# A change to a kernel

A Trainium2 kernel in Tile. Each change is traced through the code before it is run; then its result is given, and at the end why.

## The inputs

The reference program's inputs, by name, type and shape:

~~~text
L0_attn_hidden_states: float32 [8, 512, 256]
L0_attn_attention_mask: float32 [4, 256]
L0_attn_rel_embeddings: float32 [128, 256]
L0_attn_Wq: float32 [256, 256]
L0_attn_bq: float32 [256]
L0_attn_Wk: float32 [256, 256]
L0_attn_bk: float32 [256]
L0_attn_Wv: float32 [256, 256]
L0_attn_bv: float32 [256]
L0_attn_Wo: float32 [256, 256]
L0_attn_bo: float32 [256]
L0_attn_ln_scale: float32 [256]
L0_attn_ln_bias: float32 [256]
L0_ffn_W1: float32 [1024, 256]
L0_ffn_b1: float32 [1024]
L0_ffn_W2: float32 [256, 1024]
L0_ffn_b2: float32 [256]
L0_ffn_scale: float32 []
L1_attn_Wqkv: float32 [768, 256]
L1_attn_bqkv: float32 [768]
L1_attn_Wproj: float32 [256, 256]
L1_attn_bproj: float32 [256]
L1_ffn_router_weight: float32 [32, 256]
L1_ffn_router_bias: float32 [32]
L1_ffn_gate_w: float32 [32, 128, 256]
L1_ffn_up_w: float32 [32, 128, 256]
L1_ffn_down_w: float32 [32, 256, 128]
L1_ffn_shared_gate_w: float32 [256, 256]
L1_ffn_shared_up_w: float32 [256, 256]
L1_ffn_shared_down_w: float32 [256, 256]
~~~

## The kernel

This version passes the check below. Parts that the changes do not touch are left out, as marked.

~~~python
from collections import deque
from contextlib import ExitStack
from functools import partial
import numpy as np
import concourse.bass as bass
import concourse.tile as tile
from concourse import mybir
from concourse._compat import with_exitstack
from concourse.masks import make_identity
F32 = mybir.dt.float32
I32 = mybir.dt.int32
U32 = mybir.dt.uint32
# ... lines 13 to 15 left out
PSUM = bass.MemoryType.PSUM
DRAM = bass.MemoryType.DRAM
P = 128
B, S, H = 8, 512, 256
NT = S // P
NK = H // P
NH, HD = 16, 16
# ... lines 23 to 31 left out
NE = 32
TOPK = 4
# ... lines 34 to 37 left out
NS = NTOK * TOPK // P + NE
TILES = 8
ROW = 264
def _batch_norm_stats(nc, pool, tiles, eps, mhalf):
    n = len(tiles)
    mv = pool.tile([P, n, 2], F32, tag=f"mv{n}", name="mv")
    for i, t in enumerate(tiles):
# ... lines 45 to 58 left out
        on = self.pattern[self.n % len(self.pattern)]
        self.n += 1
        if on == "a":
            self.nc.scalar.copy(out, in_)
        else:
            self.nc.vector.tensor_copy(out, in_)
def _transpose_rows(nc, psum, evac, outT, tiles, ident):
    n = len(tiles)
    for k in range(NK):
        pt = psum.tile([P, S], F32, tag="misc", name="pt")
        for i, t in enumerate(tiles):
            nc.tensor.transpose(pt[:, i * P : (i + 1) * P], t[:, k * P : (k + 1) * P], ident)
        evac(outT[:, k, :], pt[:, : n * P])
def _l0_attention(nc, tc, a, x, ident, mhalf, carry, prefetch):
    with ExitStack() as ctx:
        pool = lambda name, bufs, **kw: ctx.enter_context(tc.tile_pool(name=name, bufs=bufs, **kw))
        wp = pool("a_w", 1)
        dram = pool("a_dram", 1, space=DRAM)
        ps_a = pool("a_psa", 2, space=PSUM)
        ps_s = pool("a_pss", 2, space=PSUM)
        ps_t = pool("a_pst", 2, space=PSUM)
        ps_c = pool("a_psc", 1, space=PSUM)
        ps_m = pool("a_psm", 1, space=PSUM)
        evac = _Evacuate(nc)
        wqk = carry.tile([P, 2, NK, NH, 32], F32, tag="w1", name="wqk")
        wq, wk = wqk[:, 0], wqk[:, 1]
        wv = wp.tile([P, NK, H], F32, tag="wv", name="wv")
        wo = carry.tile([P, NC, H], F32, tag="wo", name="wo")
        posw = carry.tile([P, 2, NG, W], F32, tag="w2", name="pos")
        posc, posp = posw[:, 0], posw[:, 1]
        bias = wp.tile([P, 4, NG], F32, tag="bias", name="bias")
        xns = [carry.tile([P, NT, H], F32, tag=f"xn{n}", name=f"xn{n}") for n in range(3)]
        xnT = carry.tile([P, NK, S], F32, tag="xnT0", name="xnT")
        def load(b):
            nc.sync.dma_start(x[b], a["x"][b].rearrange("(t p) c -> p t c", p=P))
        def misc(name):
            if now < 0:
                return ps_t.tile([P, S], F32, tag="pst", name=name)
            return ps_m.tile([P, S], F32, tag="misc", name=name)
        def busy(n, w):
            idle = misc("idle")
            for _ in range(n):
                nc.tensor.matmul(idle, w[:, :P], w[:, :S], start=True, stop=True)
        def turn(b, k):
            pt = misc("pt")
            for t in range(NT):
                nc.tensor.transpose(pt[:, t * P : (t + 1) * P], xns[b % 3][:, t, k * P : (k + 1) * P], ident)
            evac(xnT[:, k, :], pt)
        now = -1
        shift = [dram.tile([4 * P, 2 * W], F32, tag=f"shift{n}", name=f"shift{n}") for n in range(NSHIFT)]
        sm, rows = {}, {}
        vs = [wp.tile([P, NT, 2, NH // 2, 2 * HD], F32, tag=f"v{n}", name=f"v{n}") for n in range(2)]
        winc, cleared = [None] * (2 * NT), list(vs)
        for p in range(2):
            for i, width in ((0, S + 2 * P), (1, S + 3 * P)):
                w = wp.tile([P, 2, width], F32, tag=f"winc{i}{p}", name="winc")
                cleared.append(w)
                winc[2 * i + p], winc[2 * (NT - 1 - i) + p] = w[:, :, :S], w[:, :, width - S :]
        def values(b, t):
            pv = misc("pv")
            for k in range(NK):
                nc.tensor.matmul(
                    pv[:, :H], xnT[:, k, t * P : (t + 1) * P], wv[:, k, :], start=k == 0, stop=k == NK - 1
                )
            by_head = lambda w: w.rearrange("p (h d) -> p h d", d=HD)
            for o in range(2):
                s = slice(o * H // 2, (o + 1) * H // 2)
                nc.vector.tensor_tensor(
                    vs[b % 2][:, t, o, :, HD * o : HD * o + HD], by_head(pv[:, s]), by_head(rows["bv"][:, s]), ALU.add
                )
# ... lines 129 to 144 stand in the diff
                for m in (n, n + 1):
                    nc.scalar.activation(sm[b, g][m], pqs[n], AF.Identity, bias=bias[:, m, g : g + 1], scale=scale)
            return [partial(half, wq, 0, -SCALE), partial(half, wk, 2, 1.0)]
        first = projection(0, 0)
        with tc.tile_pool(name="a_pos", bufs=1) as pp:
            b_rows = {n: pp.tile([P, NH, 32], F32, tag=n, name=n) for n in ("bq", "bk")}
            relT = pp.tile([P, NK, P], F32, tag="relT", name="relT")
            oh = pp.tile([P, 2, W], F32, tag="oh", name="oh")
            tail = pp.tile([P, 2], F32, tag="tail", name="tail")
            nc.sync.dma_start(wk.rearrange("p k h e -> p k (h e)"), a["wk_pad"].rearrange("(k p) m -> p k m", p=P))
            nc.sync.dma_start(relT, a["relT"].rearrange("(k p) m -> p k m", p=P))
            nc.scalar.dma_start(b_rows["bk"].rearrange("p h e -> p (h e)"), a["bk_pad"].partition_broadcast(P))
            nc.sync.dma_start(wq.rearrange("p k h e -> p k (h e)"), a["wq_pad"].rearrange("(k p) m -> p k m", p=P))
            nc.scalar.dma_start(b_rows["bq"].rearrange("p h e -> p (h e)"), a["bq_pad"].partition_broadcast(P))
            nc.sync.dma_start(oh, a["onehot"].rearrange("t p w -> p t w"))
            nc.scalar.dma_start(tail, a["tail"])
            nc.sync.dma_start(wv, a["wv"].rearrange("(k p) m -> p k m", p=P))
            for name in ("bv", "bo", "ln_scale", "ln_bias"):
                rows[name] = (wp if name == "bv" else carry).tile([P, H], F32, tag=name, name=name)
            nc.sync.dma_start(rows["bv"], a["bv"].partition_broadcast(P))
            aside = wp.tile([P, 2, P], F32, tag="aside", name="aside")
            nc.sync.dma_start(aside[:, 0, :], a["later"])
            nc.sync.dma_start(aside[:, 1, :], a["earlier"])
            zeros = pp.tile([P, 8 * W], F32, tag="zeros", name="zeros")
            nc.gpsimd.memset(zeros, 0.0)
            for d in shift:
                nc.sync.dma_start(d.rearrange("(p q) w -> p (q w)", p=P), zeros)
            nc.sync.dma_start(wo, a["wo_rows"].rearrange("(g p) m -> p g m", p=P))
            for name in ("bo", "ln_scale", "ln_bias"):
                nc.sync.dma_start(rows[name], a[name].partition_broadcast(P))
            for b in range(1, 5):
                load(b)
            def normalized(pool, b):
                stats = []
                def measure(t):
                    stats.append(_batch_norm_stats(nc, pool, [x[b][:, i, :] for i in (t, t + 1)], 1e-5, mhalf))
                def norm(t):
                    for i in range(2):
                        _normalize(nc, xns[b % 3][:, t + i, :], x[b][:, t + i, :], *stats[t // 2], i)
                return [partial(f, t) for f in (measure, norm) for t in (0, 2)]
            ready = normalized(pp, 0)
            measure, norm = ready[:2], ready[2:]
            def position_keys(lhsT, out):
                ps = misc("pk_ps")
                keys = ps[:, :H].rearrange("p (h d) -> p h d", d=HD)
                for k in range(NK):
                    nc.tensor.matmul(keys, lhsT(k), wk[:, k, :, :HD], start=k == 0, stop=k == NK - 1)
                nc.vector.tensor_tensor(
                    out, keys, b_rows["bk"][:, :, :HD], ALU.add
                )
            pk = pp.tile([P, NH, 32], F32, tag="pk", name="pk")
            ends = []
            def products():
                for (w, name), e0 in (((wq, "bq"), HD), ((wk, "bk"), HD + 2)):
                    for n, f in enumerate(ends):
                        e = e0 + n
                        for part in (w[:, 0], w[:, 1], b_rows[name]):
                            prod = pp.tile([P, NH, HD], F32, tag="prod", name="prod", bufs=4)
                            nc.gpsimd.tensor_tensor(prod, part[:, :, :HD], f, ALU.mult)
                            nc.vector.tensor_reduce(
                                part[:, :, e : e + 1].rearrange("p h e -> p (h e)"), prod, AX.X, ALU.add
                            )
                            yield
            pb = ps_m.tile([P, S], F32, tag="misc", name="pb")
            def bias_columns(n, name, e):
                row = pp.tile([P, NH, 32], F32, tag=f"row{n}", name=f"row{n}")
                nc.scalar.copy(row, b_rows[name])
                nc.gpsimd.memset(row[:, :, e : e + 1], 1.0)
                for g in range(NG):
                    c = NG * n + g
                    nc.tensor.matmul(
                        pb[:, c : c + 1],
                        row[:, 4 * g : 4 * g + 4, :].rearrange("p h e -> p (h e)"),
                        ident[:, 0:1],
                        start=True,
                        stop=True,
                    )
            with tc.manual_schedule():
                nc.vector.memset(pk, 0.0)
                for w in cleared[:3]:
                    nc.vector.memset(w, 0.0)
                busy(3, zeros)
                measure[0]()
                for n, c in enumerate((P - 1, 0)):
                    f = pp.tile([P, NH, HD], F32, tag=f"end{n}", name=f"end{n}")
                    position_keys(lambda k: relT[:, k, c : c + 1].to_broadcast([P, P]), f)
                    ends.append(f)
                position_keys(lambda k: relT[:, k, :], pk[:, :, :HD])
                some = products()
                next(some)
                norm[0]()
                next(some)
                measure[1]()
                next(some)
                norm[1]()
                for g in range(NG):
                    for t, dst in ((0, posc), (1, posp)):
                        pe = ps_a.tile([P, S], F32, tag="psa", name="pe")
                        nc.tensor.matmul(
                            pe[:, :W], pk[:, 4 * g : 4 * g + 4, :].rearrange("p h e -> p (h e)"), oh[:, t, :], start=True, stop=True
                        )
                        nc.scalar.mul(dst[:, g, :], pe[:, :W], (1.0, -SCALE)[t])
                for t, dst in ((0, posc), (1, posp)):
                    nc.vector.tensor_copy(
                        dst[:, :, W - 1], tail[:, t : t + 1].to_broadcast([P, NG])
                    )
                for _ in range(3):
                    next(some)
                turn(0, 0)
                turn(0, 1)
                values(0, 0)
                values(0, 1)
                bias_columns(0, "bq", HD + 2)
                bias_columns(1, "bq", HD + 3)
                for _ in some:
# ... lines 260 to 269 stand in the diff
                for w in cleared[3:]:
                    nc.vector.memset(w, 0.0)
        sb = pool("a_sb", 2)
        ctx_ps = ps_c.tile([P, S], F32, tag="ctx", name="ctx_ps")
        def near(i):
            lo, hi = max(0, i - 1), min(NT, i + 2)
            return lo, hi, (lo - i + 1) * P, (hi - i + 1) * P
        steps = [(b, g, i, p) for b in range(B) for g in range(NG) for i in range(NT) for p in range(2)]
        wins, totals = {}, {}
        reads, adds = [], []
# ... lines 280 to 289 stand in the diff
            b, g, i, p = steps[u]
            s = sm[b, g]
            pas = [ps_a.tile([P, S], F32, tag="psa", name="pa") for j in range(2)]
            for t, (src, pos) in enumerate(((s[0], posc), (s[2], posp))):
                for pa, rs in zip(pas, heads(p)):
                    nc.tensor.matmul(
                        pa[:, t * W : (t + 1) * W], src[rs, i * P : (i + 1) * P], pos[rs, g, :], start=True, stop=True
                    )
                if t == 0 and between is not None:
                    between()
            st = sb.tile([P, 4, W], F32, tag="strip", name="strip", bufs=3)
            for j in range(2):
                nc.scalar.copy(st[:, 2 * j : 2 * j + 2, :].rearrange("p t w -> p (t w)"), pas[j])
            own = sb.tile([P, 2, 2, P], F32, tag="own", name="own", bufs=3)
            nc.gpsimd.tensor_tensor(
                own,
                aside.unsqueeze(2).to_broadcast([P, 2, 2, P]),
                st[:, :, W - 1 : W].rearrange("p (j t) o -> p t j o", t=2).to_broadcast([P, 2, 2, P]),
                ALU.mult,
            )
            d = shift[u % NSHIFT]
            nc.sync.dma_start(
                bass.AP(d.tensor, d.offset + P + 1, [[2 * W, P], [2 * W * P, 4], [1, W - 1]]), st[:, :, : W - 1]
            )
            wc = winc[u % (2 * NT)]
            wk_ = sb.tile([P, 2, WIN], F32, tag="winp", name="winp", bufs=8)
            def read():
                lo, hi, c0, c1 = near(i)
                for t, dst in ((1, wk_[:, :, c0:c1]), (0, wc[:, :, lo * P : hi * P])):
                    nc.sync.dma_start(
                        dst,
                        bass.AP(
                            d.tensor,
                            d.offset + t * 2 * W * P + P + c0,
                            [[2 * W - 1, P], [4 * W * P, 2], [1, c1 - c0]],
                        ),
                    )
            def add():
                for t, dst in ((1, wk_[:, :, P : 2 * P]), (0, wc[:, :, i * P : (i + 1) * P])):
                    nc.gpsimd.tensor_tensor(dst, dst, own[:, t], ALU.add)
            reads.append(read)
            adds.append(add)
            if len(reads) > 1:
                reads.pop(0)()
            if len(adds) > 2:
                adds.pop(0)()
            wins[u] = wc, wk_
        def products(n):
# ... lines 338 to 365 stand in the diff
            low = sb.tile([P, 1], F32, tag="low", name="low", bufs=6)
            nc.vector.tensor_tensor_reduce(e, sc, wins[n][0][:, j, :], 1.0, -LOW, ALU.add, ALU.min, low)
            r = 2 * p + j
            r = 2 * r + g % 2
            nc.scalar.activation(e, e, AF.Exp, bias=low, scale=-1.0, accum_out=totals[b, g // 2][:, i, r : r + 1])
            return e
        def turned(es):
            banks = [ps_t.tile([P, S], F32, tag="pst", name="et_ps") for _ in range(2)]
            for j, e in enumerate(es):
                for m in range(NT):
                    for f, bank in enumerate(banks):
                        rs, c = slice(64 * f, 64 * f + 64), (j * NT + m) * 64
                        nc.tensor.transpose(bank[:, c : c + 64], e[rs, m * P : (m + 1) * P], ident[rs, rs])
            et = sb.tile([P, 2, 2, NT, 64], F32, tag="et", name="et", bufs=4)
            for f, bank in enumerate(banks):
                nc.vector.tensor_copy(et[:, f].rearrange("p j m q -> p (j m q)"), bank)
            return [et[:, :, j] for j in range(2)]
        def weigh(n, ets, part):
            b, g, i, _ = steps[n]
            odd = g % 2 == 1
            for m in range(2 * part, 2 * part + 2):
                for r, et in enumerate(ets):
                    nc.tensor.matmul(
                        ctx_ps[32 * r : 32 * r + 32, i * P : (i + 1) * P],
                        vs[b % 2][:, m, g % 2, g // 2 * 4 + r, :],
                        et[:, :, m, :],
                        start=m == 0 and i == 0 and not odd,
                        stop=m == NT - 1 and odd,
                        skip_group_check=True,
                    )
            if part == 0 or i < NT - 1 or not odd:
                return
            c = carry.tile([P, S], F32, tag="cn", name="cn", bufs=2)
            nc.scalar.copy(c, ctx_ps)
            rec = sb.tile([P, NT, 8], F32, tag="rec", name="rec")
            nc.vector.reciprocal(rec, totals.pop((b, g // 2)))
            wide = sb.tile([P, NT, P], F32, tag="wide", name="wide", bufs=1)
            nc.gpsimd.tensor_copy(
                wide.rearrange("p i (r e) -> p i r e", e=HD), rec.unsqueeze(3).to_broadcast([P, NT, 8, HD])
            )
            quotients[b].append(partial(divide, b, c, wide))
        def divide(b, c, wide):
            spread = ps_m.tile([P, S], F32, tag="misc", name="spread")
            for i in range(NT):
                nc.tensor.transpose(spread[:, i * P : (i + 1) * P], wide[:, i, :], ident)
            nc.vector.tensor_tensor(c, c, spread, ALU.mult)
            cns[b].append(c)
        def finish(b):
            xn = xns[b % 3]
            stats = []
            def out(t, bank, pool):
                po = bank("po")
                for g in range(NC):
                    nc.tensor.matmul(
                        po[:, :H], cns[b][g][:, t * P : (t + 1) * P], wo[:, g, :], start=g == 0, stop=g == NC - 1
                    )
                nc.vector.tensor_tensor(xn[:, t, :], xn[:, t, :], po[:, :H], ALU.add)
                nc.gpsimd.tensor_tensor(xn[:, t, :], xn[:, t, :], rows["bo"], ALU.add)
            def measure(t, bank, pool):
                stats.append(_batch_norm_stats(nc, pool, [xn[:, i, :] for i in (t, t + 1)], 1e-7, mhalf))
            def norm(first, bank, pool):
                for t in (first, first + 1):
                    _normalize(nc, xn[:, t, :], xn[:, t, :], *stats[first // 2], t - first)
                    nc.gpsimd.tensor_tensor(xn[:, t, :], xn[:, t, :], rows["ln_scale"], ALU.mult)
                    nc.gpsimd.tensor_tensor(xn[:, t, :], xn[:, t, :], rows["ln_bias"], ALU.add)
                    nc.gpsimd.tensor_tensor(x[b][:, t, :], x[b][:, t, :], xn[:, t, :], ALU.add)
            return [*[partial(out, t) for t in range(NT)], *[partial(f, t) for f in (measure, norm) for t in (0, 2)]]
        plan, quotients = {}, {b: deque() for b in range(B)}
        def slot(steps, fs):
            for n, f in zip(steps, fs):
                plan.setdefault(n, []).append(f)
# ... lines 437 to 456 stand in the diff
                    load(3 + u)
                if u < AHEAD - 1:
                    busy(1, posc[:, 0:2].rearrange("p g w -> p (g w)"))
            es, ets = None, deque()
            for now in range(len(steps) + 3):
                n = now
                if n < len(steps):
                    b, g, i, p = steps[n]
                    if (i, p) == (0, 0):
                        if g % 2 == 0:
                            totals[b, g // 2] = sb.tile([P, NT, 8], F32, tag="totals", name="totals", bufs=2)
                    scs, parts = products(n)
                    parts.pop(0)()
                    more = parts.pop() if parts else None
                    if n + AHEAD < len(steps):
                        strips(n + AHEAD, more)
                    else:
                        if more is not None:
                            more()
# ... lines 476 to 485 stand in the diff
                    es = new
                if n % 2 and len(ets) >= 4:
                    four = [ets.popleft() for _ in range(4)]
                    weigh(n - 3, four, 0)
                elif n % 2 == 0 and n >= 4:
                    weigh(n - 4, four, 1)
                for f in plan.pop(n, ()):
                    f()
                for f in prefetch.get(n - len(steps), ()):
                    f(misc, sb)
            for n in sorted(plan):
                for f in plan[n]:
                    f()
    return rest
class _FFN:
    def __init__(self, nc, tc, a, x, ident, mhalf, carry, dram, rows):
        self.nc, self.tc, self.a, self.x, self.ident, self.mhalf = nc, tc, a, x, ident, mhalf
        self.carry, self.rows = carry, rows
        self.evac = _Evacuate(nc)
        self.b1 = carry.tile([P, NF], F32, tag="b1", name="b1")
        self.b2 = carry.tile([P, H], F32, tag="b2", name="b2")
        self.scale = carry.tile([P, 1], F32, tag="scale", name="scale")
        self.token_rows = [dram.tile([16, H], F32, tag=f"token_rows{n}", name=f"token_rows{n}") for n in range(2)]
        self.xn, self.xnT, self.stats, self.w = {}, {}, {}, {}
    def constants(self, *_):
        nc, a = self.nc, self.a
        nc.sync.dma_start(self.b1, a["b1_col"])
        nc.sync.dma_start(self.b2, a["b2"].partition_broadcast(P))
        nc.sync.dma_start(self.scale, a["lora_scale"].partition_broadcast(P))
    def load(self, *_):
        nc, a = self.nc, self.a
        self.w1 = self.carry.tile([P, NK, FF], F32, tag="w1", name="w1")
        nc.sync.dma_start(self.w1, a["w1T"].rearrange("(k p) m -> p k m", p=P))
    def load2(self, *_):
        nc, a = self.nc, self.a
        self.w2 = self.carry.tile([P, NF, H], F32, tag="w2", name="w2")
        nc.sync.dma_start(self.w2, a["w2T"].rearrange("(k p) m -> p k m", p=P))
    def prefetch(self):
        return {
            -200: [self.constants],
            -12: [self.load],
            -8: [partial(self.measure, 0)],
            -6: [partial(self.norm, 0)],
            -5: [partial(self.turn, 0, 0)],
            -4: [partial(self.turn, 0, 1)],
            -3: [self.spread_first],
            0: [self.load2],
        }
    def measure(self, b, bank, pool):
        self.stats[b] = _batch_norm_stats(
            self.nc, pool, [self.x[b][:, t, :] for t in range(NT)], 1e-5, self.mhalf
        )
    def norm(self, b, bank, pool):
        nc = self.nc
        xn = self.xn[b] = (pool if b else self.carry).tile([P, NT, H], F32, tag="xn" if b else "xn0", name="xn")
        for t in range(NT):
            _normalize(nc, xn[:, t, :], self.x[b][:, t, :], *self.stats[b], t)
            if t == 0:
                nc.sync.dma_start(self.token_rows[b % 2], xn[1:17, 0, :])
    def even_rows(self, b, half, pool, tag):
        even = pool.tile([P, 4, H], F32, tag=tag, name="even")
        rows = self.token_rows[b % 2].rearrange("(i two) c -> two i c", two=2)[0]
        self.nc.sync.dma_start(even, rows[4 * half : 4 * half + 4].partition_broadcast(P))
        return even
    def spread_first(self, *_):
        self.first = self.even_rows(0, 0, self.carry, "xn2")
    def spread(self, b, pool):
        even = [self.even_rows(b, 0, pool, "even0") if b else self.first, self.even_rows(b, 1, pool, "even1")]
        w1 = pool.tile([P, NK, FF], F32, tag="w1b", name="w1b")
        w2 = pool.tile([P, NF, H], F32, tag="w2b", name="w2b")
        self.w[b] = even, w1, w2
    def turn(self, b, k, bank, pool):
        nc = self.nc
        if k == 0:
            self.xnT[b] = (pool if b else self.carry).tile([P, NK, S], F32, tag="xnT" if b else "xnT0", name="xnT")
        xnT = self.xnT[b]
        pt = bank("pt")
        for t in range(NT):
            nc.tensor.transpose(pt[:, t * P : (t + 1) * P], self.xn[b][:, t, k * P : (k + 1) * P], self.ident)
        self.evac(xnT[:, k, :], pt)
        if k == NK - 1:
            self.odd = self.carry.tile([P, NK, 8], F32, tag="odd", name="odd", bufs=2)
            nc.vector.tensor_scalar(self.odd, xnT[:, :, 2:17:2], self.scale, None, ALU.mult)
    def fold(self, b, n):
        nc = self.nc
        even, w1, w2 = self.w[b]
        for i in range(4):
            if n < 2:
                cols = slice(i * H, (i + 1) * H)
# ... lines 575 to 587 left out
    def run(self, rest, after):
        nc, tc, x, rows = self.nc, self.tc, self.x, self.rows
        with ExitStack() as ctx:
# ... lines 591 to 597 left out
            def bank(name):
                return ps_m.tile([P, S], F32, tag="misc", name=name)
            empty = wp.tile([P, ROW], F32, tag="empty", name="empty")
            spare = wp.tile([P, NS], I32, tag="spare", name="spare")
            def hidden(b, f):
                ph = ps_h.tile([P, S], F32, tag="psh", name="ph")
                for k in range(NK):
                    nc.tensor.matmul(
                        ph, self.w[b][1][:, k, f * P : (f + 1) * P], self.xnT[b][:, k, :], start=k == 0, stop=k == NK - 1
# ... lines 607 to 615 left out
            def fill(n):
                part = slice(n * NS // B, (n + 1) * NS // B)
                to = rows.rearrange("(s p) c -> p s c", p=P)[:, part]
                filled.append(nc.sync.dma_start(to, empty.unsqueeze(1).to_broadcast([P, NS // B, ROW])))
            def number():
                with nc.allow_non_contiguous_dma(reason="a column of rows"):
                    filled.append(
# ... lines 623 to 626 left out
            with tc.manual_schedule():
# ... lines 628 to 632 left out
                for b in range(B):
                    hT = sb.tile([P, NF, S], F32, tag="hT", name="hT")
                    for f in range(NF):
                        hidden(b, f)
                        if rest:
                            rest.pop(0)(bank, sb)
# ... lines 639 to 651 left out
                        if f == 0:
                            self.measure(b + 1, bank, sb)
                        elif f == 2:
                            self.norm(b + 1, bank, sb)
# ... lines 656 to 659 left out
                        elif f in (4, 5):
                            self.turn(b + 1, f - 4, bank, sb)
# ... lines 662 to 671 left out
class _L1Inputs:
# ... lines 673 to 694 left out
    def norm(self, u):
        rstd, shift = self.stats.pop(u)
        xl = self.xl[u] = self.wp.tile([P, NT, H], F32, tag="xl", name="xl")
        for t, rows in enumerate(_halves(self.x, u)):
# ... lines 699 to 701 left out
class _Recorded:
    def __init__(self, engine):
        self.engine, self.last = engine, None
    def __getattr__(self, name):
        def call(*args, **kw):
            self.last = getattr(self.engine, name)(*args, **kw)
            return self.last
        return call
def _l1(nc, tc, a, x, out, ident, mhalf, rows, results, filled, inputs, early):
    U = B
    seen = lambda u: 4 if u % 4 < 2 else 8
    with ExitStack() as ctx:
# ... lines 714 to 716 left out
        sb = routing.enter_context(tc.tile_pool(name="m_sb", bufs=2, side="right"))
# ... lines 718 to 726 left out
        for half in range(2):
            s = slice(half * P, (half + 1) * P)
# ... lines 729 to 734 left out
            shared.append((gate, up, down))
# ... lines 736 to 744 left out
        rb, before, earlier, pages = (consts[n] for n in ("router_bias", "before", "earlier", "pages"))
# ... lines 746 to 759 left out
        def after(ins, others):
            info = mybir.DependencyInfo(mybir.DependencyClass.Sync, mybir.DependencyReason.DATA)
            for o in others:
                tc.add_manual_dep(ins.ins, o.ins.name, info, reason="rows of DRAM")
        def scatter(group, to, index, source, last):
            ins = nc.gpsimd.indirect_dma_start(
                to, bass.IndirectOffsetOnAxis(ap=index, axis=0), source, None, bounds_check=last
            )
            tc.declare_no_dep(ins.ins, group=group, reason="rows are distinct")
            tc.add_to_no_dep_group(group, ins.ins)
            if group == "results":
                tc.declare_no_dep(ins.ins, group="gathers", reason="rows gathered are finished")
            if group == "rows":
                after(ins, filled)
            scattered[group].append(ins)
            return ins
        waiting = deque()
        def pace(free=False):
            for _ in range(min(2, len(waiting))):
                ins = waiting.popleft()()
                if not free:
                    after(ins, [vec.last])
        def busy(n, behind=()):
            idle = quick("idle")
            for _ in range(n):
                ins = nc.tensor.matmul(idle, inputs.wqkv[:, 0, :P], inputs.wqkv[:, 1, :S], start=True, stop=True)
                if behind:
                    after(ins, behind)
# ... lines 788 to 793 left out
        prods, sums, sc, softs, values, turned = {}, {}, {}, {}, {}, {}
# ... lines 795 to 802 left out
        def turn1(u, c):
# ... lines 804 to 806 left out
            for t in range(NT):
                nc.tensor.transpose(pt[:, t * P : (t + 1) * P], inputs.xl[u][:, t, c * P : (c + 1) * P], ident)
            nc.scalar.copy(xlT[u][:, c, :], pt)
        def project(u, c):
            to, tag, bufs = ((q, "q", 3), (k, "k", 6))[c // NK]
            if c % NK == 0:
                to[u] = ap.tile([P, NK, S], F32, tag=tag, name=tag, bufs=bufs)
            pq = quick("pq")
            for i in range(NK):
                nc.tensor.matmul(
                    pq, inputs.wqkv[:, i, c * P : (c + 1) * P], xlT[u][:, i, :], start=i == 0, stop=i == NK - 1
                )
            nc.scalar.activation(to[u][:, c % NK, :], pq, AF.Identity, bias=inputs.bcol[:, c : c + 1])
# ... lines 820 to 843 left out
        def summed(u, g):
            ps = quick("ps")
            for c in range(NK):
                for j in range(4):
                    nc.tensor.matmul(
# ... lines 849 to 853 left out
                        skip_group_check=True,
# ... lines 855 to 857 left out
        def scored(u, g):
            if g == 0:
                sc[u] = ap.tile([P, 8, NT * NH], F32, tag="sc", name="sc")
            pt = quick("pts")
            for t in range(NT):
                nc.tensor.transpose(pt[:, t * P : (t + 1) * P], sums[u, g][:, t * P : (t + 1) * P], ident)
            nc.scalar.copy(
                sc[u][:, 4 * g : 4 * g + 4, :].rearrange("p j (t h) -> p t j h", h=NH),
                pt.rearrange("p (t j e) -> p t j e", t=NT, e=32)[:, :, :, :NH],
            )
        def softmax1(u):
            s = sc[u][:, : seen(u), :]
# ... lines 870 to 873 left out
        def softmax2(u):
            s = sc[u][:, : seen(u), :]
# ... lines 876 to 879 left out
        def weighted(u, m):
            n, r = of_row(u, m)
            values[u, m] = w = ap.tile([P, NT, H], F32, tag="value", name="value", bufs=3)
            vec.tensor_tensor(
# ... lines 884 to 886 left out
                sc[u][:, m, :].rearrange("p (r c) -> p r c", r=2).unsqueeze(3).to_broadcast([P, 2, 2 * NH, HD]),
                ALU.mult,
            )
        def gathered(u, m):
            if m == 0:
                turned[u] = [ps_o.tile([P, S], F32, tag=f"pso{c}", name=f"ao{c}") for c in range(NK)]
            w, last = values.pop((u, m)), m == seen(u) - 1
            for c, ps in enumerate(turned[u]):
                for t in range(NT):
                    nc.tensor.matmul(
                        ps[:, t * P : (t + 1) * P],
                        w[:, t, c * P : (c + 1) * P],
                        ident,
                        start=m == 0 and t == 0,
                        stop=last,
                        is_transpose=True,
                        skip_group_check=True,
                    )
            if last:
                aoT = ap.tile([P, NK, S], F32, tag="aoT", name="aoT")
                for c, ps in enumerate(turned[u]):
# ... lines 908 to 933 left out
        def norm2(u):
# ... lines 935 to 938 left out
            for t, part in enumerate(_halves(x, u)):
                nc.scalar.activation(
                    xn[u][:, t, :], part, AF.Identity, bias=shift[:, t : t + 1], scale=rstd[:, t : t + 1]
# ... lines 942 to 944 left out
        def turn2(u):
            xT[u] = (sb if u + 1 < U else keep).tile([P, NK, S], F32, tag="xT", name="xT", bufs=1)
            for c in range(NK):
                pt = quick("pt2")
                for t in range(NT):
                    nc.tensor.transpose(pt[:, t * P : (t + 1) * P], xn[u][:, t, c * P : (c + 1) * P], ident)
# ... lines 951 to 975 left out
            same = sb.tile([P, NT, 4, 4], F32, tag="same", name="same", bufs=1)
# ... lines 977 to 1016 left out
        def count(u):
# ... lines 1018 to 1020 left out
            whole = sb.tile([NE, 1], I32, tag="whole", name="whole")
            vec.tensor_scalar(whole, ps[:NE, :1], float(P - 1), None, ALU.add)
            vec.tensor_scalar(whole, whole, -P, None, ALU.bitwise_and)
            vec.tensor_copy(room[:, u + 1 : u + 2], whole)
            more = sb.tile([NE, 1], F32, tag="more", name="more")
# ... lines 1026 to 1042 left out
        def send(u):
            (sel, w, share), tab = chosen.pop(u), tabs.pop(u)
# ... lines 1045 to 1047 left out
            for i in range(4):
                nc.tensor.matmul(by[:, i, :], tab[:, i : i + 1].to_broadcast([NE, P]), ident[:NE, :NE], start=True, stop=True)
# ... lines 1050 to 1065 left out
            slot = sb.tile([P, NT, TOPK], I32, tag="slot", name="slot")
            vec.tensor_scalar(slot, top[:, :, :TOPK], 1.0, None, ALU.subtract)
# ... lines 1068 to 1077 left out
            vec.scalar_tensor_tensor(
                pay[:, :, :, H + 1], weight, ROUTE_SCALE, share.unsqueeze(2).to_broadcast([P, NT, TOPK]), ALU.mult, ALU.mult
            )
            vec.tensor_copy(pay[:, :, :, H].bitcast(I32), dest[:, NT * u : NT * u + NT, :])
            for t in range(NT):
                for i in range(TOPK):
                    waiting.append(
                        partial(scatter, "rows", rows, slot[:, t, i : i + 1].bitcast(U32), pay[:, t, i, :], NS * P - 1)
# ... lines 1086 to 1116 left out
        def experts():
# ... lines 1118 to 1127 left out
            for c, width in enumerate((P, NS - P)):
                nc.tensor.matmul(
                    ps[:, c * P : c * P + width],
                    index[:, c : c + 1].to_broadcast([P, P]),
                    ident[:, :width],
# ... lines 1133 to 1138 left out
        def at(time, f, *args):
            events.append((time, len(events), partial(f, *args)))
        def hop(f, *args, first, then):
            made = []
            def begin():
                made.append(f(*args))
                next(made[0])
            at(first, begin)
            at(then, lambda: next(made[0], None))
        def prepare(u, t):
            for c in range(NK):
                at(t + 0.6 * c, turn1, u, c)
            for c in range(2 * NK):
                at(t + 1.6 + 1.9 * c + (17 if c >= NK and t > 0 else 0), project, u, c)
# ... lines 1153 to 1184 left out
        def routed(u, t, n):
# ... lines 1186 to 1194 left out
            if u + 2 == U:
                late_shared.append(u)
# ... lines 1197 to 1202 left out
            hop(count, u, first=t + 23.4 + late / 2, then=t + 25.0 + late)
            if u + 2 != U:
                at(t + (30.9 if rear else 19.6 if n == 8 else 18.9), gated, u, 0)
            hop(take, u, first=t + 26.0 + late, then=t + 27.8 + late)
# ... lines 1207 to 1210 left out
            hop(send, u, first=t + 28.0 + late, then=t + 30.5 + late * 1.8)
            for r in range(2 if u + 2 != U else 0):
                hop(add_shared, u, r, first=t + 32.6 + late + r, then=t + 36.5 + late * 2 + 0.7 * r)
# ... lines 1214 to 1240 left out
        with tc.manual_schedule():
# ... lines 1242 to 1253 left out
            for ins in scattered["rows"][-5::2]:
                busy(2, [ins])
# ... lines 1256 to 1261 left out
        def fetch(s):
            r = tp.tile([P, ROW], F32, tag="r", name="r", bufs=TILES + 3)
            ins = nc.sync.dma_start(r, rows[s * P : (s + 1) * P, :])
            after(ins, scattered["rows"][-16:])
            return r
        def numbers(s):
            _, found = nc.values_load_multi_w_load_instructions(
# ... lines 1269 to 1272 left out
                skip_runtime_bounds_check_because="all but the bits of an expert's number are masked out",
            )
            return dict(enumerate(found, s))
        def spread(r):
            pt = ps_r.tile([P, S], F32, tag="psr", name="ptr")
            for k in range(NK):
                nc.tensor.transpose(pt[:, k * P : (k + 1) * P], r[:, k * P : (k + 1) * P], ident)
# ... lines 1280 to 1293 left out
        def turned_hidden(hid):
            pt = ps_t.tile([P, S], F32, tag="pst", name="pth")
            nc.tensor.transpose(pt[:, :P], hid, ident)
# ... lines 1297 to 1306 left out
        def gather(u, t, sent):
# ... lines 1308 to 1310 left out
            ins = nc.sync.dma_start(
# ... lines 1312 to 1314 left out
            tc.declare_no_dep(ins.ins, group="results", reason="its results are those sent")
            tc.add_to_no_dep_group("gathers", ins.ins)
            after(ins, sent)
        def add(b, t, part):
            w = z[b, t]
            if part == 0:
                nc.vector.tensor_tensor(w[:, :2, :], w[:, :2, :], w[:, 2:, :], ALU.add)
            else:
                to = _halves(x, b)[t]
                nc.vector.tensor_tensor(to, to, w[:, part - 1, :], ALU.add)
# ... lines 1325 to 1332 left out
        def finish(b, s):
            sent = scattered["results"][-16:]
            for t in range(NT):
                beside.setdefault(s + 3 + 3 * t, []).append(partial(gather, b, t, sent))
                for part in range(3):
                    beside.setdefault(s + 8 + 3 * t + part, []).append(partial(add, b, t, part))
            for r in range(2):
                beside.setdefault(s + 22 + r, []).append(partial(put, b, (r,)))
        with tc.manual_schedule():
            tiles, which, rTs, made, hidTs = {}, {}, {}, {}, {}
            weights = lambda s: store[:, bass.ds(which[s], 1), :].rearrange("p e c -> p (e c)")
            for s in range(TILES):
                tiles[s] = fetch(s)
            for s in range(-3, NS):
# ... lines 1347 to 1350 left out
                if 0 <= s + 2 < NS:
                    if (s + 2) % 8 == 0:
                        which.update(numbers(s + 2))
                    made[s + 2] = expert_hidden(weights(s + 2), rTs.pop(s + 2))
# ... lines 1355 to 1358 left out
                result(weights(s), tiles.pop(s), hidTs.pop(s))
# ... lines 1360 to 1369 left out
            for t in range(NT):
                for part in range(3):
                    add(B - 1, t, part)
                put(B - 1, t)
@with_exitstack
def decoder_kernel(ctx: ExitStack, tc: tile.TileContext, a: dict, out: bass.AP):
    nc = tc.nc
    keep = ctx.enter_context(tc.tile_pool(name="keep", bufs=1))
    x = []
    for b in range(B):
        x.append(keep.tile([P, NT, H], F32, tag=f"x{b}", name=f"x{b}"))
    nc.scalar.dma_start(x[0], a["x"][0].rearrange("(t p) c -> p t c", p=P))
    ident = keep.tile([P, P], F32, tag="ident", name="ident")
    make_identity(nc, ident)
# ... lines 1384 to 1388 left out
    with ExitStack() as carried:
        carry = carried.enter_context(tc.tile_pool(name="carry", bufs=1))
        ffn = _FFN(nc, tc, a, x, ident, mhalf, carry, dram, rows)
        rest = _l0_attention(nc, tc, a, x, ident, mhalf, carry, ffn.prefetch())
        with tc.tile_pool(name="early", bufs=1, side="right") as early:
# ... lines 1394 to 1396 left out
            _l1(nc, tc, a, x, out, ident, mhalf, rows, results, filled, inputs, early)
# ... lines 1398 to 1402 left out
def _constants():
    onehot = np.zeros((2, P, W), np.float32)
    j = np.arange(W - 1)
    for t, r in enumerate((127 - j, j - 127)):
# ... lines 1407 to 1417 left out
    tiles = np.arange(NB).reshape(B // 2, 2, 2, 2).transpose(2, 0, 1, 3).reshape(NB)
    before = (i[None, :] < i[:, None]).astype(np.float32).reshape(16)
# ... lines 1420 to 1438 left out
def _experts(gate, up, down):
    first = np.concatenate([gate, up], axis=1).transpose(0, 2, 1).reshape(NE, NK, P, H).transpose(0, 2, 1, 3)
    return np.concatenate([first.reshape(NE, P, NK * H), down.transpose(0, 2, 1)], axis=2)
# ... lines 1442 to 1486 left out
~~~

## The check

Each version is built for the chip and then run in the instruction-level simulator with its race detector on. The run must end, and the outputs must be finite and agree with the reference within bounds. A version can fail by a data race, a semaphore race, a deadlock, NaN or inf, wrong values, a read of memory that it has not written, or a refusal by the build. The simulator fills memory that was never written with NaN and refuses most reads of bytes that still belong to an earlier tile. Tile gives a tile its slot at its first write; tiles of one tag take their slots in the order in which the code first writes them, while other ready work may be reordered; a deadlock over slots is found when the kernel is built.

## Change 1, to the kernel above

~~~diff
--- before.py
+++ after.py
@@ -129,16 +129,16 @@
         def projection(b, g):
             pqs = {}
             def half(w, n, scale, part):
-                if part == 0:
-                    pq = pqs[n] = misc("pq")
-                    for k in range(NK):
-                        nc.tensor.matmul(
-                            pq,
-                            w[:, k, 4 * g : 4 * g + 4, :].rearrange("p h e -> p (h e)"),
-                            xnT[:, k, :],
-                            start=k == 0,
-                            stop=k == NK - 1,
-                        )
+                if part < NK:
+                    if part == 0:
+                        pqs[n] = misc("pq")
+                    nc.tensor.matmul(
+                        pqs[n],
+                        w[:, part, 4 * g : 4 * g + 4, :].rearrange("p h e -> p (h e)"),
+                        xnT[:, part, :],
+                        start=part == 0,
+                        stop=part == NK - 1,
+                    )
                     return
                 if n == 0:
                     sm[b, g] = [sb.tile([P, S], F32, tag=f"sm{m}", name=f"sm{m}") for m in range(4)]
@@ -260,10 +260,12 @@
                     pass
                 values(0, 2)
                 values(0, 3)
-                first[0](0)
+                for k in range(NK):
+                    first[0](k)
                 bias_columns(2, "bk", HD)
                 bias_columns(3, "bk", HD + 1)
-                first[1](0)
+                for k in range(NK):
+                    first[1](k)
                 flat = bias.rearrange("p n g -> p (n g)")
                 nc.vector.tensor_scalar(flat[:, : 2 * NG], pb[:, : 2 * NG], -SCALE, None, ALU.mult)
                 nc.vector.tensor_copy(flat[:, 2 * NG :], pb[:, 2 * NG : 4 * NG])
@@ -280,10 +282,10 @@
         cns = {b: [] for b in range(B)}
         rest = []
         def project(b, g):
-            def whole(f):
-                f(0)
-                f(1)
-            return [partial(whole, f) for f in projection(b, g)]
+            def last(f):
+                f(NK - 1)
+                f(NK)
+            return [part for f in projection(b, g) for part in (partial(f, 0), partial(last, f))]
         def heads(p):
             return [slice(32 * r, 32 * r + 32) for r in (2 * p, 2 * p + 1)]
         def strips(u, between=None):
@@ -338,28 +340,38 @@
             b, g, i, p = steps[n]
             s = sm[b, g]
             scs = [ps_s.tile([P, S], F32, tag="pss", name="sc") for j in range(2)]
+            near_keys(n, scs, 0)
             cut = i * P
             def part(side_, c0, c1):
                 for sc, rs in zip(scs, heads(p)):
                     nc.tensor.matmul(
-                        sc[:, c0:c1], s[side_][rs, cut : cut + P], s[2 + side_][rs, c0:c1], start=c0 == 0, stop=False,
+                        sc[:, c0:c1], s[side_][rs, cut : cut + P], s[2 + side_][rs, c0:c1], start=False, stop=False,
                         skip_group_check=True,
                     )
             parts = [partial(part, side_, c0, c1) for side_, c0, c1 in ((0, 0, cut), (1, cut, S)) if c0 < c1]
             return scs, parts
-        def near_keys(n, j, sc):
+        halves = {}
+        def near_keys(n, scs, turn_):
             i = steps[n][2]
             lo, hi, c0, c1 = near(i)
             for m in range(lo, hi):
-                nc.tensor.matmul(
-                    sc[:, m * P : (m + 1) * P],
-                    wins[n + 2 * (m - i)][1][:, j, (i - m + 1) * P : (i - m + 2) * P],
-                    ident,
-                    start=False,
-                    stop=m == hi - 1,
-                    is_transpose=True,
-                    skip_group_check=True,
-                )
+                for j, sc in enumerate(scs):
+                    f = (j + turn_) % 2
+                    rs = slice(64 * f, 64 * f + 64)
+                    ins = nc.tensor.matmul(
+                        sc[:, m * P + 64 * f : m * P + 64 * f + 64],
+                        wins[n + 2 * (m - i)][1][rs, j, (i - m + 1) * P : (i - m + 2) * P],
+                        ident[rs, rs],
+                        start=turn_ == 0 and m == lo,
+                        stop=turn_ == 1 and m == hi - 1,
+                        is_transpose=True,
+                        skip_group_check=True,
+                    )
+                    if turn_ == 1 and m == lo:
+                        info = mybir.DependencyInfo(mybir.DependencyClass.Sync, mybir.DependencyReason.DATA)
+                        tc.add_manual_dep(ins.ins, halves[j].ins.name, info, reason="the halves of the array share a bank")
+                        if n==0: print("DEP", ins.ins.name, halves[j].ins.name)
+                    halves[j] = ins
         def weights(n, j, sc):
             b, g, i, p = steps[n]
             e = sb.tile([P, S], F32, tag="e", name="e", bufs=4)
@@ -437,20 +449,20 @@
         for b in range(B):
             n = 8 * NG * b
             for g in range(1, NG):
-                slot((n + 8 * g - 8, n + 8 * g - 7), project(b, g))
+                slot([max(n + 8 * g - 9 + m, 0) for m in range(4)], project(b, g))
             slot((n + 21, n + 35), [lambda b=b: quotients[b].popleft()()] * 2)
             done = finish(b)
             if b + 1 == B:
                 rest.extend(done)
                 continue
-            slot((n + 36, n + 37, n + 38, n + 39, n + 40, n + 41, n + 48, n + 49), [partial(f, misc, sb) for f in done])
-            slot((n + 24, n + 25), project(b + 1, 0))
-            slot(range(n + 26, n + 30), [partial(values, b + 1, t) for t in range(NT)])
-            slot((n + 20, n + 22), [partial(turn, b + 1, k) for k in range(NK)])
+            slot((n + 36, n + 37, n + 38, n + 43, n + 40, n + 47, n + 48, n + 49), [partial(f, misc, sb) for f in done])
+            slot(range(n + 23, n + 27), project(b + 1, 0))
+            slot(range(n + 27, n + 31), [partial(values, b + 1, t) for t in range(NT)])
+            slot((n + 19, n + 20), [partial(turn, b + 1, k) for k in range(NK)])
             slot((n - 8, n - 7, n, n + 1) if b else (0, 1, 8, 9), normalized(sb, b + 1))
         with tc.manual_schedule():
             for f in first:
-                f(1)
+                f(NK)
             for u in range(AHEAD):
                 strips(u)
                 if u >= 2:
@@ -476,10 +488,8 @@
                         for todo in (reads, adds):
                             if todo:
                                 todo.pop(0)()
-                    new = []
-                    for j in range(2):
-                        near_keys(n, j, scs[j])
-                        new.append(weights(n, j, scs[j]))
+                    near_keys(n, scs, 1)
+                    new = [weights(n, j, sc) for j, sc in enumerate(scs)]
                 if n <= len(steps):
                     if es:
                         ets.extend(turned(es))
~~~

### Trace

1. The diff, hunk by hunk.
 - `projection`: `half` issues one K-chunk matmul per `part`. `pqs[n] = misc("pq")` comes at part 0 and the evacuation at `part == NK`.
 - Prologue: `first[0]` and `first[1]` loop over `range(NK)`.
 - `project`: four pieces per group, (0), (NK-1 and NK), for wq and then wk.
 - `products`: calls `near_keys(n, scs, 0)` first, and `part` loses its start flag.
 - `near_keys`: 64-row transposes in two turns over the two `pss` banks, with one manual dependency and a print.
 - Plan: new slots for project, turn, values and finish.
 - Main loop: `first` ends with `f(NK)`, and turn 1 precedes both `weights`.

2. Sizes. `NK` = 2 and `heads` takes 32-row slices, four heads to a group. NH = 16 then gives NG = 4, so a batch has 32 steps and there are 256 in all. `load(3 + u)` for u >= 2 must cover batches 5 to 7 after `load(1..4)`, so AHEAD = 5.

3. Does a split projection deadlock on the single `misc` slot of `ps_m`? The tile stays open from piece 1 to piece 2. In local steps the open spans are 31-32 (the -1 and 0 of the next batch), 1-2, 7-8, 9-10, 15-16, 17-18, 23-24 and 25-26. Other users of `misc`:
 - divide at 21 and at 35 = 3;
 - `out` at 36, 37, 38 and 43, which are 4, 5, 6 and 11;
 - `turn` at 19 and 20;
 - `values` at 27 to 30.
 None falls inside a span. For batch 0, group 1, the steps are 0, 0, 1, 2, and both wq pieces run in step 0. The FFN prefetch turns at -5 and -4 are steps 251 and 252, local 27 and 28 of batch 7, where nothing is open. No slot deadlock arises.

4. Is `sm` ready and free? Group g has its wq pieces at 8g-9 and 8g-8 and its wk pieces at 8g-7 and 8g-6. Strips of group g start in step 8g-5, after 8g-6. The slots come from group g-2, whose last products step is 8g-9, before the write at 8g-8. Group 0 of batch b+1 ends at 26 and its strips start at 27.

5. Is `xnT` overwritten early? `turn(b+1)` runs at 19 and 20. The last read by `project(b, 3)` is at 18. The projection of b+1 starts at 23, and `values` ends at 30, before the next turn.

6. `finish` pairs out 0-3 with 36, 37, 38 and 43, measure(0) with 40 and measure(2) with 47, then the norms with 48 and 49. measure(2) reads tiles 2 and 3 after step 43, so the statistics are complete.

7. In the prologue, do two open `pq` tiles exhaust `ps_t`? It has two buffers. After `first[1]` nothing takes `misc` until both `f(NK)` calls, and `pb` was taken earlier from `ps_m`. This fits.

8. Are the windows written before turn 0 reads them? At n = 0, block m = 1 needs `wins[2]`. Five strips have been issued, so reads 0 to 3 and adds 0 to 2 are out. At a middle n, reads reach n+3 and adds n+2, while the need is read n+2 and add n. For n = 253, read 255 was drained at 251. `winp` has 8 buffers and at step n the tiles that hold slots are n-2 to n+4, which is 7, since n+5 is first written in the next step. The last use of n-3 was turn 1 at n-1, before `strips(n + 5)`.

9. Values. With lhsT = window[64 rows, 128 columns] and moving `ident[rs, rs]`, the output is [128, 64] at columns `m*P + 64f`, which is the same placement as the full transpose. For sc0, turn 0 writes f = 0 and turn 1 f = 1; sc1 is the reverse. Every half is covered once.

10. Flags. `start=turn_ == 0 and m == lo` clears a bank's bits once, and later blocks overwrite clear columns. `part` without start adds where a bit is set and overwrites elsewhere. Turn 1 adds, because both parts have covered all 512 columns: `more` always runs inside `strips` or in the else branch. The Trainium skill limits the never-accumulating transpose to 1- and 2-byte elements, and these are fp32. The sums are right if the writes are ordered.

11. Are the writes ordered? Before the change, each score tile took K = 32 matmuls from a single row strip and then K = 128 transposes over every row. Now at p = 1:
 - sc0 takes turn 0 on rows 0-63;
 - `part` uses rows 64-95;
 - turn 1 uses rows 64-127.
 At p = 0:
 - sc0 has turn 0 on rows 0-63, `part` on 0-31 and turn 1 on 64-127;
 - sc1 has turn 0 on rows 64-127, `part` on 32-63 and turn 1 on 0-63.
 Disjoint row strips thus follow one another into one bank, over all four partition quadrants.

12. Does queue order settle that? The Trainium skill's PSUM page says different row tiles may not access one PSUM bank at the same time and that software must synchronise them. It measured the error between row tiles of one tiling mode. Its TensorE page says matmuls start and end in program order, yet row tiles overlap in flight with starts about 4 ns apart. Start order therefore does not keep the second off the bank.

13. What closes it? The only added edge is `tc.add_manual_dep(ins.ins, halves[j].ins.name, ...)` at `turn_ == 1 and m == lo`. It ties turn 1 to the last turn 0 write of that bank. No edge ties `part` to turn 0. At n = 0, p = 0, sc1 goes from rows 64-127 to rows 32-63 with nothing between them but sc0's `part` matmul. Nor is turn 1 tied to `part`: at n = 0, sc0 goes from rows 0-31 to rows 64-127.

14. Does a change of tile height from 64 to 32 rows drain the array? The Trainium skill does not say. If it does, these pairs are ordered. The edge itself joins two instructions of one engine, and whether it becomes a real wait is not shown. The print at n == 0 shows that this edge was being inspected.

15. Weighing. Slots, windows, bits and values close. What stays open is one PSUM bank written from disjoint row strips, which the single manual edge covers only in part. It is met from the first step on. A pass would rest on the switch of tile height, or on the later strip being counted as ordered. The likelier forecast is a PSUM bank conflict reported between TensorE writes of `near_keys` and `part`, or between the two turns.

Verdict before the run: it fails with a data race (chance of passing: 40 in 100).

### Result

The version failed with a data race.

~~~text
PsumBankConflict: PSUM bank conflict (core 0): PE WRITE(sc_455) and the earlier PE WRITE(sc_455) both use PSUM bank 2, partitions 0-31, and nothing orders them: the earlier instruction is PE instruction #80 and engine PE is only synchronized with PE instructions through #77. PSUM collision: two Tensor Engine matmuls from different row tiles (stationary operands at SBUF partitions 0 and 64, tiling mode 64x128) write the same PSUM bank quadrant (partitions 0-127 and 0-127) without ordering. The PE array runs different row tiles of one tiling mode concurrently; on trn2 this is NRT error 1004 (PSUM_COLLISION) at 4 or more fp32 columns per matmul and silently wrong sums at 1-2 columns.
Prior Instruction I-459 :  PE Matmult wait:S[DMAHW1_49]>=80 out=[dt.float32@sc_455_set+128:[[512, 128], [1, 64]]] in=[dt.float32@ident_67_set:[[128, 64], [1, 64]], dt.float32@winp_408_set:[[768, 64], [1, 128]]] start_tensor_calc=False stop_tensor_calc=False is_transpose=True tile_size=(64, 128) tile_position=(0, 0) 
Current Instruction I-480 :  PE Matmult out=[dt.float32@sc_455_set+64:[[512, 128], [1, 64]]] in=[dt.float32@ident_67_set+8256:[[128, 64], [1, 64]], dt.float32@winp_376_set+49280:[[768, 64], [1, 128]]] start_tensor_calc=False stop_tensor_calc=False is_transpose=True tile_size=(64, 128) tile_position=(64, 0) 
~~~

## Trying a fix

The earlier write, PE #80 (I-459), is the turn 0 transpose of sc_455 at m = 1, f = 0: column 128, rows 0-63. The current one, I-480, is turn 1 at m = 0, f = 1: column 64, rows 64-127. For j = 0, `halves[j]` is I-459, so the edge of `near_keys` already joins this pair. Yet I-480 carries no wait and PE is synchronized with itself only through #77: the edge between two TensorE instructions gave queue order alone. The line at fault is `tc.add_manual_dep(ins.ins, halves[j].ins.name, ...)`. Both turns must fill one bank, so a repair must supply a real wait or an explicit drain. Another engine can carry the wait: a small copy that waits for turn 0, and that turn 1 waits for. The strip copies would not serve, since the last steps have none.

~~~diff
--- before.py
+++ after.py
@@ -355,4 +355,5 @@
             i = steps[n][2]
             lo, hi, c0, c1 = near(i)
+            info = mybir.DependencyInfo(mybir.DependencyClass.Sync, mybir.DependencyReason.DATA)
             for m in range(lo, hi):
                 for j, sc in enumerate(scs):
@@ -369,8 +370,11 @@
                     )
                     if turn_ == 1 and m == lo:
-                        info = mybir.DependencyInfo(mybir.DependencyClass.Sync, mybir.DependencyReason.DATA)
-                        tc.add_manual_dep(ins.ins, halves[j].ins.name, info, reason="the halves of the array share a bank")
-                        if n==0: print("DEP", ins.ins.name, halves[j].ins.name)
+                        tc.add_manual_dep(ins.ins, halves[2].ins.name, info, reason="the halves of the array share a bank")
                     halves[j] = ins
+            if turn_ == 0:
+                mark = sb.tile([P, 1], F32, tag="low", name="mark", bufs=6)
+                halves[2] = nc.vector.tensor_copy(mark, ident[:, 0:1])
+                for j in range(2):
+                    tc.add_manual_dep(halves[2].ins, halves[j].ins.name, info, reason="the halves of the array share a bank")
         def weights(n, j, sc):
             b, g, i, p = steps[n]
~~~

The vector copy waits for the last turn 0 write of both banks, and the first turn 1 write of each bank waits for the copy, so PE is synchronized past #80. Every wait points back in program order, which excludes a cycle. The copy borrows a slot of "low": three of six per step, with short lives and no new space. The risks are that a cross-engine edge is dropped too, and that the 32-row `part` writes are reported next, though they preceded I-480 unflagged. Chance of passing: 77 in 100.

The patched version passed the check.

The run confirms that a wait through the Vector engine orders the two turns, with both turns and their 64-row tiles kept; the patched version was not run on a chip. It cures the reported fault. It gives up some freedom: turn 1 also waits for the Vector work queued ahead of `mark`, and each step takes a third "low" slot. Neither the pair turn 0 and `part` nor `part` and turn 1 got a wait.

## Why change 1 failed

The deciding rule is in the message and on the Trainium skill's PSUM page: different row tiles of one tiling mode must not write one bank quadrant unordered. Before the change the near-key transposes used all 128 rows, and each score tile's `part` writes kept to one 32-row strip, so no score tile met two row tiles of one mode.

Such a collision harms a chip when the accesses overlap; these writes are 64 columns wide, in the range where error 1004 was measured. Here `part` and strip matmuls stand between, and the skill says matmuls start and complete in program order, so real overlap is unclear; not run.

The trace in hindsight. Steps 11 and 12 decided it: disjoint row strips into one bank, with queue order no protection. Step 15 is false in "which the single manual edge covers only in part": the reported pair is one that the edge joins, and it gave no wait. Step 13 put the weight on `part`, which the edge leaves out; step 15 kept "or between the two turns" as an alternative, and that was the fault.

Step 14's doubt about a real wait is settled: there was none. Its tile-height doubt is settled for the checker only. The 32-row `part` matmuls stood between the two reported 64-row writes and did not order them, so the checker takes no change of height as a drain. Yet the patched version puts no wait between turn 0 and `part`, or between `part` and turn 1, and those pairs of different heights were not reported. AHEAD = 5 in step 2 rests on an inference, its line being left out.

To carry over. When TensorE writes from different row tiles of one tiling mode, of whatever height, reach the same quadrant of one PSUM bank, check that a real completion wait or an explicit drain stands between them; a manual dependency between two TensorE instructions gave neither here.
